# A change to a kernel

A Trainium2 kernel in raw Bass for eight cores. Each change is traced through the code before it is run; then its result is given, and at the end why.

## The inputs

From the reference program:

~~~python
kernel_name = 'mk_recurrent_d2_jaxref_r8_0ba7a1'
~~~

The reference program's inputs, by name, type and shape, before any split over the cores:

~~~text
L0_attn_x: float32 [4, 256, 512]
L0_attn_wq: float32 [512, 512]
L0_attn_wk: float32 [512, 512]
L0_attn_wv: float32 [512, 512]
L0_attn_wo: float32 [512, 512]
L0_ffn_gate_w: float32 [8, 512]
L0_ffn_gate_b: float32 [8]
L0_ffn_expert_w: float32 [8, 512, 512]
L0_ffn_expert_b: float32 [8, 512]
L1_attn_w_qkv: float32 [768, 512]
L1_attn_b_qkv: float32 [768]
L1_attn_w_dense: float32 [512, 512]
L1_attn_b_dense: float32 [512]
L1_ffn_router_w: float32 [4, 512]
L1_ffn_A: float32 [4, 16, 512]
L1_ffn_B: float32 [4, 512, 16]
~~~

## The kernel

This version passes the check below. Parts that the changes do not touch are left out, as marked.

~~~python
from collections import namedtuple
from contextlib import ExitStack
import numpy as np
import concourse.bass as bass
from concourse import mybir
from concourse.alu_op_type import AluOpType as ALU
F32 = mybir.dt.float32
F16 = mybir.dt.float16
BF16 = mybir.dt.bfloat16
U32 = mybir.dt.uint32
ACT = mybir.ActivationFunctionType
AX = mybir.AxisListType
CORES = 8
BATCH, SEQ, C = 4, 256, 512
P = 128
TILES = SEQ // P
CH = C // P
QT = (TILES, 1)
HEADS, HD = 32, 16
KV_HEADS = 8
GROUP = 4
PAIRS = GROUP // 2
GROUPS = HEADS // GROUP
BLK = 64
MAXROW = 3 * HD
# ... lines 26 to 29 left out
RANK, LORA = 16, 4
# ... lines 31 to 39 left out
LATE = W_QKV0 // 512
# ... lines 41 to 44 left out
SLOTS = 6
# ... lines 46 to 50 left out
def build(nc, a):
    ctx = ExitStack()
    with ctx:
# ... lines 54 to 63 left out
        w_b = sb("w_b", [P, 2, 512], F16)
# ... lines 65 to 72 left out
        ident16 = sb("ident16", [P, P], F16)
# ... lines 74 to 100 left out
        kT1 = w_all[:, LATE].rearrange("p a c (r n) -> p (a c) r n", r=2)
        qT1 = w_all[:, LATE + 1].rearrange("p a c (j n) -> p (a c) j n", j=PAIRS)[:, :, :, 0:P]
        qmT = sb("qmT", [P, PAIRS, SEQ], F16)
        p32 = sb("p32", [P, 4 * 512])
# ... lines 105 to 123 left out
        first = sb("first", [P, 1], mybir.dt.int32)
# ... lines 125 to 127 left out
        chosenT = sb("chosenT", [EXPERTS, SEQ], F16)
# ... lines 129 to 134 left out
        mid = sb("mid", [P, LORA * RANK])
        mid16 = sb("mid16", [P, 2, LORA * RANK], F16)
        midT = sb("midT", [P, P], F16)
# ... lines 138 to 140 left out
        psT = ps("psT", [P, 512])
        psO = ps("psO", [P, 512])
        tT = psT[:, :].bitcast(F16)
        o_ps = psO[:, 0:TILES * GROUP * (HD + 1)].rearrange("p (t h v) -> p t h v", t=TILES, h=GROUP)
        both = """x_in xn bn mv var rstd xt_ps xt_hi xt_lo proj small rope v_hi v_lo qk_hi qk_again qk_lo cleared logits top top_at top_f
            attn at_ps at_hi at_lo out th gated weighed"""
        one = """const x_32 x_out w_hi w_lo ones made masks rot cosx swap flags
# ... lines 148 to 154 stand in the diff
        pieces, until = [], {}
        def block_of(e):
            return (e + LATE) % EXPERTS
        def weight(name, dst, src, at, width):
            step = SLOT // width
            for c in range(0, CH, step):
                pieces.append((dst[:, :, c:c + step, at:at + width], src[c // step]))
            until[name] = len(pieces)
        def small_weight(name, dst, src):
            pieces.append((dst, src))
            until[name] = len(pieces)
        for part in range(3):
            weight(f"qkv0_{part}", w_all[:, part], a["w_qkv0"][part], 0, 512)
            if part == 0:
                small_weight("small", w_small[:], a["w_small"])
        for e in range(EXPERTS):
            weight(f"exp{e}", w_all[:, block_of(e)], a["w_exp"][e], 0, 512)
        weight("o0", w_o0, a["w_o0"], 0, C)
# ... lines 173 to 180 stand in the diff
            return i if i < SLOTS + EXTRA else (i - SLOTS - EXTRA) % SLOTS
        def piece_ahead(i):
            return i - SLOTS - EXTRA if i < 2 * SLOTS + EXTRA else i - SLOTS
        def slot_at(n):
            if n < SLOTS:
                return slots[:, n, :]
            half, n = (late[0], n - SLOTS) if n < SLOTS + 2 else (late[1], n - SLOTS - 2)
            return half[:, SLOT * n:SLOT * (n + 1)]
        def piece(i):
            dst, src = pieces[i]
# ... lines 191 to 195 left out
        def halves(n):
            return n - WHOLE
# ... lines 198 to 200 left out
        split_by = [until["exp0"] + k for k in range(2 * GROUPS + 2)]
        class Pieces:
            count = WHOLE
            def until(self, up_to):
# ... lines 205 to 212 left out
        def stacked(l, part, lo, hi):
            src = heads(rot, lo, hi)
            return src.unsqueeze(2).broadcast_to([P, KV_HEADS, 2, HD]) if l == 1 and part == 1 else src
# ... lines 216 to 222 left out
        def maxima_before(n):
            return 3 * min(n, GROUPS) + 2 * max(n - GROUPS, 0)
        def score_banks(l):
            return 3 if l == 0 else 2
        start_pe = [("turn", 0, 0), ("keep_warm", 2), ("queries0", 0), ("turn", 0, 1), ("queries0", 1), ("proj", 0, 1, 0), ("small", 0), ("proj", 0, 0, 1),
                    ("proj", 0, 1, 1), ("ranks",), ("proj", 0, 0, 2)]
        start_act = [("turn", 0, 0), ("turn", 0, 1), ("weights", 4), ("natural",), ("proj", 0, 0, 0), ("weights", 5), ("stack", 0, 0, 0), ("proj", 0, 1, 0), ("weights", 7),
                     ("stack", 0, 1, 0), ("proj", 0, 0, 1), ("stack", 0, 0, 1), ("proj", 0, 1, 1), ("stack", 0, 1, 1), ("proj", 0, 0, 2), ("weights", 8)]
        start_dve = [("turn", 0, 0), ("flags",), ("turn", 0, 1), ("weights", 4), ("proj", 0, 0, 0), ("natural",), ("weights", 5), ("again", 0, 0), ("proj", 0, 1, 0),
                     ("small", 0), ("choose", 0), ("weights", 6), ("proj", 0, 0, 1), ("weights", 7), ("again", 1, 0), ("proj", 0, 1, 1), ("ranks",),
                     ("again", 0, 1), ("again", 1, 1), ("proj", 0, 0, 2), ("weights", 8)]
# ... lines 234 to 246 stand in the diff
        def on_pe(x):
            return x[0] not in OFF_PE
        def out0_bank(t):
# ... lines 250 to 253 left out
        START_BANK = {("queries0", 0): 2, ("queries0", 1): 2, ("turn", 0, 0): 0, ("turn", 0, 1): 1, ("proj", 0, 0, 0): 2, ("proj", 0, 1, 0): 4, ("small", 0): 3, ("proj", 0, 0, 1): 5, ("proj", 0, 1, 1): 6,
                      ("ranks",): 2, ("proj", 0, 0, 2): 1, ("keep_warm", 2): 6}
        BETWEEN_BANK = {("turn", 1, 1): 5, ("keep_warm", 4): 0, ("proj", 1, 1, 0): 6, ("turn", 1, 0): 0, ("proj", 1, 1, 1): 1, ("proj", 1, 0, 1): 2, ("queries", 0): 5,
                        ("proj", 1, 1, 2): 6, ("keys", 0): 0, ("small", 1): 5, ("out0", 0): 2, ("out0", 1): 1, ("out0_rest", 0): 2, ("out0_rest", 1): 1,
                        ("y", 0): 4, ("y", 1): 3, ("gate", 0): 4, ("gate", 1): 3}
        def program(job, start, run0, between, run1):
            for x in start:
                job(START_BANK.get(x, 0), *x)
            run0(turns(0))
            for x in between:
                job(BETWEEN_BANK.get(x, 0), *x)
            run1(turns(1))
# ... lines 266 to 271 stand in the diff
        def turned_chunk(l):
            return psW[:, 0:P * TILES] if l == 0 else psT[:, K_AT // 2:K_AT // 2 + P * QT[l]]
        def queries(x, pair):
            return qT[x.group % 2][:, pair, :] if x.layer == 0 else qT1[:, x.group, pair, :]
        def keys(x, pair):
            return kT[x.group % 2][:, pair, :, :] if x.layer == 0 else kT1[:, x.group, :, :]
# ... lines 278 to 280 left out
        def exact_place(x):
            at, w = (0, 3 * 512) if x.layer == 0 else (2 * 512 * (x.group % 2), 2 * 512)
            return p32[:, at:at + w]
# ... lines 284 to 289 left out
        def low_place(x):
            if x.layer == 0 and x.group % 2 == 1:
                return w_o1[:].rearrange("p i c n -> p (i c n)")[:, 0:3 * 512]
# ... lines 293 to 299 stand in the diff
        def last_low(x):
            return max(x.n - 1, 0) if x.layer == 0 else max(GROUPS, x.n - 1)
        def last_in_place(x):
# ... lines 303 to 306 left out
        def _(sp):
            for t in range(TILES):
                sp.dma_start(x0[:, t, :], a["x"][:, t, :]).then_inc(s[f"x_in{t}"], 16)
            for i in range(N):
                if i == WHOLE:
                    sp.dma_start(const[:], a["const"]).then_inc(s["const"], 16)
                if i >= SLOTS + EXTRA:
                    if piece_ahead(i) < WHOLE:
                        sp.wait_ge(s["proj0"], TILES)
                    else:
                        sp.wait_ge(s["w_lo"], halves(piece_ahead(i) + 1))
# ... lines 318 to 322 left out
        def _(pool):
# ... lines 324 to 338 left out
            def clear(l):
                for t in range(TILES):
                    pool.memset(ks[l][:, t, :, MAXROW:FLAG], 1.0)
                    last = pool.memset(ks[l][:, t, :, FLAG + 1:BLK], 0.0)
                for t in range(QT[l]):
                    pool.memset(qs[l][:, t, :, MAXROW:FLAG], 0.0)
                    last = pool.memset(qs[l][:, t, :, FLAG + 1:BLK], 0.0)
                last.then_inc(s[f"cleared{l}"], 1)
            def clear_keys():
                pool.wait_ge(s["expert"], UNITS)
                pool.memset(w_all[:, LATE].rearrange("p a c n -> p (a c n)").bitcast(F32), 0.0).then_inc(s["off_diag"], 1)
            clear(0)
            pool.iota(iota, [[int(XS), SEQ]], base=0, channel_multiplier=0, allow_small_or_imprecise_dtypes=True)
# ... lines 352 to 358 left out
            def job(_, kind, *at):
                if kind == "var":
                    rms(1, *at)
                elif kind == "clear":
                    clear(*at)
                elif kind == "stack":
                    l, t, part = at
                    if l == 0:
                        m = number0(t, part)
                        lo, hi = 512 * m, 512 * (m + 1)
                    else:
                        m, lo, hi = PROJ1[t, part]
                    pool.wait_ge(s[f"qk_hi{l}"], m + 1)
                    dst, src, low = stacks(l, t, part), stacked(l, part, lo, hi), (2 if part == 1 else 1) * HD
# ... lines 373 to 379 stand in the diff
                    pool.wait_ge(s["chosen_T"], 1)
                pool.tensor_tensor(low_place(x)[:, 0:w], exact_place(x)[:, 0:w], high_place(x)[:, 0:w],
                                   ALU.subtract).then_inc(s["p_lo"], 1)
# ... lines 383 to 395 left out
        def _(act):
            so_far = Pieces()
            def split(up_to):
                for i in so_far.until(up_to):
                    act.wait_ge(*staged(i))
                    if i == until[f"exp{EXPERTS - 1}"]:
                        act.wait_ge(s["w_lo"], halves(SLOTS + EXTRA))
                    if i == until[f"exp{EXPERTS - LATE - 1}"]:
                        act.wait_ge(s["v_ps"], TILES)
                    dst, src = piece(i)
                    act.activation(dst[:, 0], src, ACT.Copy, scale=WS).then_inc(s["w_hi"], 1)
            def job(bank, kind, *at):
                ps = bank_of[bank]
                half = ps.bitcast(F16)
                if kind in ("weights", "high"):
                    split(*at)
                elif kind == "turn":
                    l, t = at
                    act.wait_ge(s[f"xt_ps{l}"], done(l, t))
                    if l == 0:
                        act.activation(x32T[:, :, t * P:(t + 1) * P], ps.rearrange("p (c n) -> p c n", c=CH),
                                       ACT.Copy, scale=XS * WS).then_inc(s["x_32"], 1)
                    act.activation(xT[:, 0, :, t * P:(t + 1) * P], ps.rearrange("p (c n) -> p c n", c=CH),
                                   ACT.Copy, scale=XS).then_inc(s[f"xt_hi{l}"], 1)
                elif kind == "proj":
                    l, t, part = at
                    if l == 0 and part < 2:
# ... lines 423 to 428 left out
                        act.activation(dst2[:, :, 1], src2[:, :, 0], ACT.Copy, scale=rope0[:, t, 2:3]).then_inc(s["rot"], 1)
                    elif l == 0:
                        act.wait_ge(s["v_ps"], t + 1)
                        act.activation(vs[0][:, t, :, 0:HD], heads(ps, 0, 512), ACT.Copy, scale=OUT).then_inc(s["v_hi0"], 1)
                    elif part == 1:
                        act.wait_ge(s["cosx"], PROJ1[t, part][0] + 1)
                        act.activation(vs[1][:, t, :, 0:HD], heads(ps, 128, 256), ACT.Copy, scale=OUT).then_inc(s["v_hi1"], 1)
                elif kind == "stack":
# ... lines 437 to 444 left out
                    act.activation(dst[..., 0:HD], stacked(l, part, lo, hi), ACT.Copy).then_inc(s[f"qk_hi{l}"], 1)
                    if l == 1:
                        j = 1 if part == 1 else 2
                        act.activation(dst[..., j * HD:(j + 1) * HD], stacked(l, part, lo, hi), ACT.Copy).then_inc(s["qk_again1"], 1)
                elif kind == "gather" and at[0] == 0:
                    act.wait_ge(s["gather"], 1)
                    for c in range(CH):
                        last = act.activation(xs[0][c][:], psBW[:, c // 2, SEQ * (c % 2):SEQ * (c % 2 + 1)], ACT.Copy)
                    last.then_inc(s["xs_hi"], 1)
                elif kind == "chosen":
                    act.wait_ge(s["chosen_T"], 1)
                    act.activation(permT[:], half[:, 0:TILES * SEQ].rearrange("p (t n) -> p t n", t=TILES), ACT.Copy, scale=XS * WS).then_inc(s["permT"], 1)
                    act.activation(chosenT[:], half[0:EXPERTS, TILES * SEQ:(TILES + 1) * SEQ], ACT.Copy, scale=XS).then_inc(s["chosenT"], 1)
                elif kind == "natural":
                    act.wait_ge(s["xn0"], TILES)
                    act.activation(x_nat[:, 0], xn[:], ACT.Copy, scale=XS).then_inc(s["nat_hi"], 1)
                elif kind == "split_y":
                    t, = at
                    act.wait_ge(s["mixed"], UNITS - 1 + t)
                    act.activation(y_split[:, 0, t, :], ffn[:, t, :], ACT.Copy, scale=OUT).then_inc(s["y_hi"], 1)
                elif kind == "choose" and at[0] == 1:
                    act.wait_ge(s["r_bias"], 1)
                    act.activation(r_exp[:], logits[1][:, 0, 0:LORA], ACT.Exp, bias=r_bias[:, 0:1]).then_inc(s["r_exp"], 1)
                elif kind == "gate":
                        t, = at
                        act.wait_ge(s["y_ps"], done(1, t))
                        act.activation(th[:, t, :], ps, ACT.Tanh, scale=0.5 * OUT).then_inc(s["th0"], 1)
                elif kind == "queries" and at[0] == 0:
                    act.wait_ge(s["queries1"], 1)
# ... lines 474 to 486 stand in the diff
            def turned(x):
                turned_queries_of(x)
                turned_keys_of(x)
            def turned_queries_of(x):
                act.wait_ge(s["t1"], x.n + 1)
                act.activation(qT[x.group % 2][:], turned_queries(x.layer), ACT.Copy).then_inc(s["q_t"], 1)
            def turned_keys_of(x):
                if x.n > 1:
                    act.wait_ge(s["st"], x.n - 1)
                dst, src = kT[x.group % 2], tT[:, K_AT:K_AT + PAIRS * SEQ].rearrange("p (j n) -> p j n", j=PAIRS)
                act.activation(dst[BLK:P, :, 1, :], src[BLK:P], ACT.Copy).then_inc(s["k_low"], 1)
            def with_maxima(x):
                act.wait_ge(s["t2"], x.n + 1)
                act.activation(qmT[:, :, 0:P * QT[x.layer]], turned_queries(x.layer), ACT.Copy).then_inc(s["qm_t"], 1)
            def softmax(x, part):
                n, w = x.n, score_banks(x.layer)
                scale = HD ** -0.5 if x.layer == 0 else 1.0 / HD
                src = scores_place(x).rearrange("p a n -> p (a n)")
                if part == 0:
# ... lines 506 to 508 left out
                    act.activation(high_place(x), src, ACT.Exp, scale=scale).then_inc(s["p_hi"], 1)
                else:
                    if n:
# ... lines 512 to 518 stand in the diff
                act.activation(aT[l][:, 0, c, :], turned_chunk(l), ACT.Copy, scale=XS).then_inc(s[f"at_hi{l}"], 1)
            def run0(these):
                turned(these[0])
                job(3, "gather", 0)
                turned(these[1])
                job(6, "proj", 0, 1, 2)
# ... lines 525 to 537 left out
                    split(split_by[2 * k + 3])
                split(until["kv1"])
                job(0, "split_y", 0)
                split(until["q1"])
# ... lines 542 to 548 stand in the diff
                        softmax(these[k - 1], 0)
                    if k < GROUPS:
                        with_maxima(these[k])
                    if k:
# ... lines 553 to 559 stand in the diff
            act.activation(r_bias[:], minus_half[:, 0:1], ACT.Exp)
            program(job, start_act, run0, between_act, run1)
        @block.vector
        def _(dve):
# ... lines 564 to 567 left out
            def split(up_to):
                for i in so_far.until(up_to):
                    dst, src = piece(i)
                    dve.wait_ge(s["w_hi"], halves(i + 1))
                    dve.scalar_tensor_tensor(out=dst[:, 1], in0=src, scalar=WS, in1=dst[:, 0],
                                             op0=ALU.mult, op1=ALU.subtract).then_inc(s["w_lo"], 1)
# ... lines 574 to 599 left out
            def choose():
# ... lines 601 to 606 left out
            def slots_of(ps):
# ... lines 608 to 614 left out
                with nc.allow_low_precision(reason="a whole number up to 8"):
                    dve.tensor_reduce(first[:], early[:], AX.X, ALU.add).then_inc(s["first"], 1)
# ... lines 617 to 628 left out
            def router_logits(ps):
                dve.wait_ge(s["small1"], 1)
                dve.tensor_scalar(logits[1][:, 0, 0:LORA], ps[:, 0:LORA], OUT, None, ALU.mult).then_inc(s["logits1"], 1)
                dve.tensor_copy(mid[:], ps[:, LORA:LORA + LORA * RANK]).then_inc(s["mid_raw"], 1)
# ... lines 633 to 640 left out
            def gates():
# ... lines 642 to 654 left out
                dve.tensor_tensor(each, each, r_gate[:].unsqueeze(2).broadcast_to([P, LORA, RANK]), ALU.mult).then_inc(s["mid"], 1)
                dve.wait_ge(s["mid"], 1)
                dve.tensor_copy(mid16[:, 0, :], mid[:]).then_inc(s["mid_hi"], 1)
                dve.wait_ge(s["mid_hi"], 1)
                dve.tensor_tensor(mid16[:, 1, :], mid[:], mid16[:, 0, :], ALU.subtract).then_inc(s["mid_lo"], 1)
# ... lines 660 to 669 left out
            def late_values(l, t, ps, lo, hi):
# ... lines 671 to 673 left out
            def job(bank, kind, *at):
# ... lines 675 to 720 left out
                elif kind == "proj":
# ... lines 722 to 728 left out
                    if l == 1:
                        n_h, half = KV_HEADS if part == 1 else HEADS // 2, HD // 2
# ... lines 731 to 761 left out
                elif kind == "gate":
# ... lines 763 to 779 left out
                elif kind == "queries" and at[0] == 1:
                    dve.wait_ge(s["queries1"], 2)
                    dve.tensor_copy(qT1[:, GROUPS // 2:GROUPS, :, :],
# ... lines 783 to 792 stand in the diff
                                             op0=ALU.add, op1=ALU.mult).then_inc(s["gated1"], 1)
                elif kind == "out1":
                    dve.wait_ge(s["gated1"], 1)
# ... lines 796 to 801 left out
            def k_turned(x):
# ... lines 803 to 805 left out
                dst, src = kT[x.group % 2], tT[:, K_AT:K_AT + PAIRS * SEQ].rearrange("p (j n) -> p j n", j=PAIRS)
                dve.tensor_copy(dst[0:BLK, :, 0, :], src[0:BLK]).then_inc(s["k_t"], 1)
            def maxima(x, lo=0, hi=3):
                at, first, q = maxima_before(x.n), GROUP * x.group, qs[x.layer]
                for j in range(lo, min(hi, score_banks(x.layer))):
                    dve.wait_ge(s["s_ps"], at + j + 1)
                    if x.layer == 0 and j == 0:
                        out, src = q[:, 0, first:first + GROUP, MAXROW], psS[:, at % 2, :].rearrange("p (h k) -> p h k", h=GROUP)
                    else:
                        pair = j - (x.layer == 0)
                        out = q[:, QT[x.layer] - 1, first + PAIRS * pair:first + PAIRS * (pair + 1), MAXROW]
                        src = psS[:, (at + j) % 2, :].rearrange("p (h k) -> p h k", h=PAIRS)
                    dve.tensor_reduce(out, src, AX.X, ALU.max, negate=True).then_inc(s["s_max"], 1)
            def outputs(x):
                l, g, n = x
                w = QT[l]
                if n:
                    dve.wait_ge(s[f"attn{(n - 1) // GROUPS}"], (n - 1) % GROUPS + 1)
                dve.wait_ge(s["pv"], n + 1)
                dve.reciprocal(recip[:, 0:w], o_ps[:, 0:w, :, HD]).then_inc(s["recip"], 1)
                dve.wait_ge(s["recip"], n + 1)
                if g % 2 == 0 and g:
                    dve.wait_ge(s[f"at_ps{l}"], g // 2)
                at = GROUP * HD * (g % 2)
                dst = attn[l][:, :, at:at + GROUP * HD].rearrange("p t (h d) -> p t h d", d=HD)
                dve.tensor_tensor(dst, o_ps[:, 0:w, :, 0:HD], recip[:, 0:w].unsqueeze(3).broadcast_to([P, w, GROUP, HD]),
                                  ALU.mult).then_inc(s[f"attn{l}"], 1)
            def low_rest(x):
                lo, hi = low_share(x), 512 * score_banks(x.layer)
                dve.wait_ge(s["p32"], x.n + 1)
                dve.wait_ge(s["pv"], last_low(x))
                dve.tensor_tensor(low_place(x)[:, lo:hi], exact_place(x)[:, lo:hi], high_place(x)[:, lo:hi],
                                  ALU.subtract).then_inc(s["p_lo_rest"], 1)
            def chunk_lo(x):
                l, c = x.layer, x.group // 2
                dve.wait_ge(s[f"at_hi{l}"], c + 1)
                dve.scalar_tensor_tensor(out=aT[l][:, 1, c, :], in0=turned_chunk(l), scalar=XS, in1=aT[l][:, 0, c, :],
                                         op0=ALU.mult, op1=ALU.subtract).then_inc(s[f"at_lo{l}"], 1)
# ... lines 844 to 846 left out
            def run0(these):
# ... lines 848 to 853 left out
                dve.wait_ge(s["first"], 1)
                loaded.append(dve.value_load(first[0:1, 0:1], min_val=1, max_val=EXPERTS))
                for k in range(GROUPS):
                    if k + 1 < GROUPS:
                        maxima(these[k + 1], 0, 2)
                    else:
                        chunk_lo(these[k - 2])
# ... lines 861 to 863 left out
                    if k > 2 and k % 2 == 1 and k + 1 < GROUPS:
                        chunk_lo(these[k - 2])
                    if k + 2 < GROUPS:
                        k_turned(these[k + 2])
                    if k == 0:
                        job(6, "proj", 0, 1, 2)
                    split(split_by[2 * k + 2 - (k == 0)])
                    if k + 1 == GROUPS:
                        split(until["kv1"])
                    job(0, "expert", k)
                    if k:
                        outputs(these[k - 1])
                low_rest(these[GROUPS - 1])
                job(0, "split_y", 0)
                job(7, "expert", EXPERTS)
                outputs(these[GROUPS - 1])
                job(0, "split_y", 1)
                chunk_lo(these[GROUPS - 1])
# ... lines 882 to 903 stand in the diff
                dve.memset(kT[i][BLK:P, :, 0, :], 0.0)
                dve.memset(kT[i][0:BLK, :, 1, :], 0.0)
            for l in range(2):
# ... lines 907 to 909 left out
            dve.tensor_copy(ident16[:], ident32)
# ... lines 911 to 921 left out
        def _(pe):
# ... lines 923 to 929 left out
            def product(out, lhs, t, w, lo, start=True, part=(0, STEPS)):
                at = slice(t * P, (t + 1) * P)
                steps = [(c, i, j) for c in range(CH) for i, j in ((0, 0), (0, 1), (1, 0))]
                for c, i, j in steps[slice(*part)]:
# ... lines 934 to 954 left out
            def turn_q(x):
                q, g, w = qs[x.layer], x.group, QT[x.layer]
                for j in range(PAIRS):
                    for t in range(w):
                        h = GROUP * g + 2 * j
                        at = (j * w + t) * P
                        last = pe.transpose(tT[:, at:at + P], q[:, t, h:h + 2, :].rearrange("p h k -> p (h k)"), ident16[:])
                return last
            def turn_qk(x):
# ... lines 964 to 969 left out
                if n > 1:
                    pe.wait_ge(s["qm_t"], n - 1)
                turn_q(x)
                for t in range(TILES):
                    for j in range(PAIRS):
                        at, h = K_AT + j * SEQ + t * P, GROUP * g + 2 * j
                        last = pe.transpose(tT[:, at:at + P], ks0[:, t, h:h + 2, :].rearrange("p h k -> p (h k)"), ident16[:])
                last.then_inc(s["t1"], 1)
            def scores(x, lo=0, hi=3):
                l, k, n = x
                used = maxima_before(n)
# ... lines 981 to 989 stand in the diff
                    if u > 1:
                        pe.wait_ge(s["s_max"], u - 1)
                    bank = psS[:, u % 2, :]
                    if l == 0 and i == 0:
                        pe.matmul(bank.rearrange("p (h k) -> p h k", h=GROUP), identb[:], mask_qk[:].unsqueeze(1).broadcast_to([P, GROUP, P]),
                                  start=True, stop=False, skip_group_check=True)
                        for j in range(PAIRS):
                            last = pe.matmul(bank[:, 2 * P * j:2 * P * (j + 1)].rearrange("p (h k) -> p h k", h=2), queries(x, j)[:, 0:P],
                                             keys(x, j)[:, :, 0:P], start=False, stop=True, skip_group_check=True)
                        last.then_inc(s["s_ps"], 1)
                    else:
                        j = i - (l == 0)
                        bank = bank.rearrange("p (h k) -> p h k", h=2)
                        pe.matmul(bank[:, :, P:SEQ], identb[:], mask_qk[:].unsqueeze(1).broadcast_to([P, 2, P]), start=True, stop=False,
                                  skip_group_check=True)
                        pe.matmul(bank, queries(x, j)[:, P * (QT[l] - 1):P * QT[l]], keys(x, j), start=False, stop=True,
                                  skip_group_check=True).then_inc(s["s_ps"], 1)
            def scores_t(x):
                l, k, n = x
                pe.wait_ge(s["qm_t"], n + 1)
                if n:
                    pe.wait_ge(s["p32"], last_in_place(x))
                place = scores_place(x)
                for bank in ((3, 4, 5) if l == 0 else ((3, 4), (5, 0))[k % 2]):
                    free(bank)
                if l == 0:
                    for j in range(PAIRS):
                        out = place[:, j, :].rearrange("p (h q) -> p h q", h=2)
                        pe.matmul(out[:, :, 0:P], identb[:], mask_kq[:].unsqueeze(1).broadcast_to([P, 2, P]), start=True, stop=False,
                                  skip_group_check=True)
                        for h in range(2):
                            pe.matmul(out[:, h, :], keys(x, j)[:, h, 0:P], qmT[:, j, :], start=False, stop=True, skip_group_check=True)
                else:
                    for j in range(PAIRS):
                        for h in range(2):
                            pe.matmul(place[:, 0, P * (2 * j + h):P * (2 * j + h + 1)], keys(x, j)[:, h, 0:P], qmT[:, j, 0:P],
                                      start=True, stop=True, skip_group_check=True)
                bank = place[:, 2 - l, :]
                at = P * (QT[l] - 1)
                pe.matmul(bank.rearrange("p (h q) -> p h q", h=GROUP), identb[:],
                          mask_kq[:].unsqueeze(1).broadcast_to([P, GROUP, P]), start=True, stop=False, skip_group_check=True)
                for j in range(PAIRS):
                    for h in range(2):
                        last = pe.matmul(bank[:, P * (2 * j + h):P * (2 * j + h + 1)], keys(x, j)[:, h, P:SEQ],
                                         qmT[:, j, at:at + P], start=False, stop=True, skip_group_check=True)
                last.then_inc(s["st"], 1)
            def values(x):
                l, g, n = x
                pe.wait_ge(s["p_lo"], n + 1)
                if low_share(x) < 512 * score_banks(l):
                    pe.wait_ge(s["p_lo_rest"], SHARED.index(n) + 1)
                if g == 0:
                    pe.wait_ge(s[f"v_lo{l}"], TILES)
                free(6)
                if n:
                    pe.wait_ge(s[f"attn{(n - 1) // GROUPS}"], (n - 1) % GROUPS + 1)
                for h in range(GROUP):
                    v = GROUP * g + h if l == 0 else g
                    for i in range(QT[l]):
                        t = i + TILES - QT[l]
                        for kt in range(t + 1):
                            if l == 0:
                                at = SEQ * h + P * t if kt == 0 else GROUP * SEQ + P * h
                            else:
                                at = 512 * kt + P * h
                            pe.matmul(o_ps[:, i, h, :], high_place(x)[:, at:at + P], vs[l][:, kt, v, 0:HD + 1], start=kt == 0, stop=False,
                                      skip_group_check=True)
                            pe.matmul(o_ps[:, i, h, 0:HD], high_place(x)[:, at:at + P], vs[l][:, kt, v, HD + 1:VW], start=False, stop=False,
                                      skip_group_check=True)
                            last = pe.matmul(o_ps[:, i, h, :], low_place(x)[:, at:at + P], vs[l][:, kt, v, 0:HD + 1], start=False,
                                             stop=kt == t, skip_group_check=True)
                last.then_inc(s["pv"], 1)
            def turn_chunk(x):
                l, g, _ = x
                if l == 0:
                    free(0)
                    held[0] = s["at_lo0"], g // 2 + 1
                elif g > 1:
                    pe.wait_ge(s[f"at_lo{l}"], g // 2)
                pe.wait_ge(s[f"attn{l}"], g + 1)
                for t in range(QT[l]):
                    last_ = pe.transpose(turned_chunk(l)[:, t * P:(t + 1) * P], attn[l][:, t, :], ident32)
                last_.then_inc(s[f"at_ps{l}"], 1)
            def taken(kind, *at):
                if kind == "turn":
                    return s[f"xt_lo{at[0]}"], done(*at)
                if kind == "small":
                    return (s["logits0"], TILES) if at[0] == 0 else (s["mid_raw"], 1)
                if kind == "proj":
                    l, t, part = at
                    if l == 1:
                        return (s["v_lo1"], done(1, t)) if part == 1 else (s["rope1"], PROJ1[t, part][0] + 1)
                    return (s["v_lo0"], t + 1) if part == 2 else (s["rope0"], number0(t, part) + 1)
# ... lines 1083 to 1089 stand in the diff
                    return s["gated0"], done(1, at[0])
                if kind == "queries0":
                    return s["rope0"], 1
                if kind == "ranks":
# ... lines 1094 to 1098 left out
                return s[{"chosen": "chosenT", "mid": "midT", "delta": "gated1", "out1": "weighed1"}[kind]], 1
            held = {}
            def free(bank):
                if bank in held:
                    pe.wait_ge(*held.pop(bank))
            def job(bank, kind, *at, lo=0, hi=STEPS):
# ... lines 1105 to 1107 left out
                half = ps.bitcast(F16)
                if lo == 0 and kind != "out0_rest" and (kind, *at) != ("queries0", 1):
                    free(bank)
                if hi == STEPS and kind not in ("out0", "keep_warm") and (kind, *at) != ("queries0", 0):
                    held[bank] = taken(kind, *at)
                if kind == "gather":
                    free((4, 0)[at[0]])
                    held[(4, 0)[at[0]]] = taken(kind, *at)
                if kind == "turn":
# ... lines 1117 to 1121 left out
                elif kind == "small":
                    l, = at
                    pe.wait_ge(s["w_lo"], halves(until["small"]))
# ... lines 1125 to 1128 left out
                    last_.then_inc(s[f"small{l}"], 1)
                elif kind == "proj":
                    l, t, part = at
                    if l == 0:
                        if part:
                            for at_lo, at_hi, late_ in ((0, STEPS // 2, 1), (STEPS // 2, STEPS, 0)):
                                if lo <= at_lo and at_hi <= hi:
                                    pe.wait_ge(s["w_lo"], halves(until[f"qkv0_{part}"] - late_))
# ... lines 1137 to 1143 left out
                    else:
                        w, row, b_at, w_at = (256, B_KV, 0, 512) if part == 1 else (256, B_Q, 128 * part, 128 * part)
                        pe.wait_ge(s["w_lo"], halves(until["kv1" if part == 1 else "q1"]))
# ... lines 1147 to 1190 left out
                elif kind == "expert":
                    u, = at
                    pe.wait_ge(s["w_lo"], halves(until[f"exp{min(u, EXPERTS - 1)}"]))
# ... lines 1194 to 1197 left out
                elif kind == "y":
                    t, = at
                    pe.wait_ge(s["w_lo"], halves(until["bias"]))
                    pe.wait_ge(s["chosenT"], 1)
                    pe.wait_ge(s["permT"], 1)
                    pe.wait_ge(s["p32"], GROUPS)
# ... lines 1204 to 1211 left out
                elif kind == "out0":
                    t, = at
                    pe.wait_ge(s["w_lo"], halves(until["o0"]))
                    pe.wait_ge(s["at_lo0"], CH - 1)
                    pe.wait_ge(s["s_max"], maxima_before(GROUPS))
# ... lines 1217 to 1223 left out
                elif kind == "queries":
# ... lines 1225 to 1228 left out
                    for j in range(HEADS // 4):
                        h = HEADS // 2 * hf + 2 * j
                        last_ = pe.transpose(half[:, j * P:(j + 1) * P], qs[1][:, 0, h:h + 2, :].rearrange("p h k -> p (h k)"), ident16[:])
                    last_.then_inc(s["queries1"], 1)
                elif kind == "keys":
# ... lines 1234 to 1236 left out
                    for h in range(KV_HEADS // 2):
                        for t in range(TILES):
                            last_ = pe.transpose(half[:, h * SEQ + t * P:h * SEQ + (t + 1) * P],
                                                 ks1[:, t, KV_HEADS // 2 * hf + h].rearrange("p r k -> p (r k)"), ident16[:])
# ... lines 1241 to 1250 stand in the diff
                        last_ = pe.matmul(ps, midT[0:(P, P // 2)[j], :], w_b[0:(P, P // 2)[j], j, :], start=j == 0, stop=j == 1)
                    last_.then_inc(s["delta"], 1)
                elif kind == "out1":
                    pe.wait_ge(s["w_lo"], halves(until["o1"]))
                    pe.wait_ge(s["at_lo1"], hi // 3)
# ... lines 1256 to 1259 left out
            def run0(these):
                job(6, "proj", 0, 1, 2, hi=STEPS // 2)
# ... lines 1262 to 1265 left out
                pe.wait_ge(s["first"], 1)
                loaded.append(pe.value_load(first[0:1, 0:1], min_val=1, max_val=EXPERTS))
# ... lines 1268 to 1270 left out
                job(6, "proj", 0, 1, 2, lo=STEPS // 2)
                for k in range(GROUPS):
                    pe.wait_ge(s["s_max"], maxima_before(k + 1))
# ... lines 1274 to 1276 left out
                    turn_q(these[k]).then_inc(s["t2"], 1)
# ... lines 1278 to 1281 left out
                    if k > 2 and k % 2 == 1:
                        turn_chunk(these[k - 2])
                    scores_t(these[k])
# ... lines 1285 to 1291 left out
                    if k:
                        values(these[k - 1])
                job(7, "expert", EXPERTS)
                values(these[GROUPS - 1])
                job(out0_bank(0), "out0", 0)
                turn_chunk(these[GROUPS - 1])
                job(y_bank(1), "y", 1)
# ... lines 1299 to 1335 stand in the diff
                add_row(bank_of[bank], B_O)
            def job_or_rest(bank, kind, *at):
                job(bank, kind, *at, lo=STEPS - 3 if kind == "out1" else 0)
            program(job_or_rest, start_pe, run0, between_pe, run1)
def kernel(**inputs):
# ... lines 1341 to 1343 left out
    rows = np.arange(W_QKV1).reshape(KV_HEADS, GROUP + 2, HD)
# ... lines 1345 to 1357 left out
    shared = {
        "w_small": chunks(np.concatenate([v["L0_ffn_gate_w"], v["L1_ffn_router_w"], v["L1_ffn_A"].reshape(-1, C)])),
        "w_qkv0": np.stack([whole(v["L0_attn_wq"]), whole(v["L0_attn_wk"]), whole(v["L0_attn_wv"])]),
        "bias": bias,
        "w_exp": np.stack([whole(w) for w in v["L0_ffn_expert_w"]]),
# ... lines 1363 to 1370 left out
    for core in range(CORES):
        b, half = divmod(core, TILES)
# ... lines 1373 to 1389 left out
~~~

## The check

Each version is built for the chip and then run in the instruction-level simulator with its race detector on. The run must end, and the outputs must be finite and agree with the reference within bounds. A version can fail by a data race, a semaphore race, a deadlock, NaN or inf, wrong values, a read of memory that it has not written, or a refusal by the build. The simulator fills memory that was never written with NaN and refuses most reads of bytes that still belong to an earlier tile.

## Change 1, to the kernel above

~~~diff
--- before.py
+++ after.py
@@ -148,7 +148,7 @@
             mid_raw chosen chosen_T chosenT permT ranks place slot_of early first perm upper nat_hi nat_lo gather xs_hi xs_lo sel twice apart mine ffn_in expert mixed y_hi y_lo y_ps resid
             t1 q_t k_t s_ps s_max t2 qm_t st p32 p_hi p_lo p_lo_rest pv recip ident k_low
             r_bias r_exp r_first r_sel r_eg r_sum r_rec r_gate mid mid_hi mid_lo mid_ps midT delta v_ps final
-            queries1 keys1 q_in k_in off_diag"""
+            queries1 keys1 q_in k_in k_first k_rest p32_first off_diag"""
         names = one.split() + [n + l for n in both.split() for l in "01"] + [f"staged{i}" for i in range(SLOTS + EXTRA)]
         s = {n: ctx.enter_context(nc.semaphore("s_" + n)) for n in names}
         block = ctx.enter_context(nc.Block())
@@ -173,8 +173,8 @@
         small_weight("bias", bias[:], a["bias"])
         weight("kv1", w_qkv1, a["w_kv1"], 512, 256)
         weight("q1", w_qkv1, a["w_q1"], 0, 512)
+        small_weight("b", w_b[:], a["w_b"])
         weight("o1", w_o1, a["w_o1"], 0, C)
-        small_weight("b", w_b[:], a["w_b"])
         N = len(pieces)
         late = [w_o0[:].rearrange("p a c n -> p (a c n)").bitcast(F32), w_qkv1[:].rearrange("p a c n -> p (a c n)").bitcast(F32)]
         def slot_no(i):
@@ -234,13 +234,14 @@
         start_pool = [("stack", 0, 0, 0), ("stack", 0, 1, 0), ("stack", 0, 0, 1), ("stack", 0, 1, 1)]
         between_pe = [("out0_rest", 1), ("y", 0), ("out0_rest", 0), ("turn", 1, 1), ("keep_warm", 4), ("proj", 1, 1, 0), ("proj", 1, 1, 1), ("turn", 1, 0),
                       ("proj", 1, 1, 2), ("proj", 1, 0, 1), ("queries", 0), ("keys", 0), ("small", 1)]
-        between_act = [("gate", 1), ("gate", 0), ("turn", 1, 1), ("high", until["o1"] - 1), ("stack", 1, 1, 0), ("turn", 1, 0), ("stack", 1, 1, 1), ("proj", 1, 1, 1),
-                       ("stack", 1, 1, 2), ("stack", 1, 0, 1), ("proj", 1, 0, 1), ("queries", 0), ("keys", 0), ("high", N)]
+        between_act = [("gate", 1), ("gate", 0), ("high", N), ("turn", 1, 1), ("stack", 1, 1, 0), ("turn", 1, 0), ("stack", 1, 1, 1), ("proj", 1, 1, 1),
+                       ("stack", 1, 1, 2), ("stack", 1, 0, 1), ("proj", 1, 0, 1), ("queries", 0), ("keys", 0)]
         between_dve = [("gate", 1), ("weigh", 1), ("resid", 1), ("var", 1), ("gate", 0), ("norm1", 1), ("weights", until["q1"]), ("turn", 1, 1), ("weigh", 0), ("resid", 0), ("var", 0),
-                       ("proj", 1, 1, 0), ("norm1", 0), ("proj", 1, 1, 1), ("turn", 1, 0), ("proj", 1, 1, 2), ("late_values", 1), ("proj", 1, 0, 1), ("late_values", 0), ("keys", 0), ("small", 1)]
+                       ("proj", 1, 1, 0), ("norm1", 0), ("proj", 1, 1, 1), ("turn", 1, 0), ("proj", 1, 1, 2), ("late_values", 1), ("proj", 1, 0, 1), ("weights", until["b"]), ("late_values", 0), ("keys", 0), ("small", 1)]
         between_pool = [("clear", 1), ("var", 1), ("var", 0), ("stack", 1, 1, 0), ("stack", 1, 1, 1), ("stack", 1, 1, 2), ("stack", 1, 0, 1)]
-        beside1 = {0: [(6, "keys", 1), (0, "queries", 1)], 2: [(0, "choose", 1)], GROUPS - 2: [(0, "gates"), (0, "weights", until["o1"])], GROUPS - 1: [(0, "weights", N)],
-                   GROUPS: [(3, "mid"), (1, "delta")]}
+        beside_pe = {0: [(6, "keys", 1), (0, "queries", 1)], 5: [(7, "mid")]}
+        beside_act = {0: [(6, "keys", 1)], 3: [(0, "choose", 1)], 5: [(7, "mid")], 8: [(1, "delta")]}
+        beside_dve = {0: [(6, "keys", 1), (0, "queries", 1)], 1: [(0, "weights", N - 1)], 2: [(0, "choose", 1)], 4: [(0, "gates")], 5: [(0, "weights", N)]}
         end = [(2, "out1"), (2, "add")]
         bank_of = [psW, psS[:, 0, :], psS[:, 1, :], psB[:, 0, :], psB[:, 1, :], psB[:, 2, :], psO[:], psT[:]]
         OFF_PE = ("gates", "add", "weights", "choose", "split_y", "late_values")
@@ -266,6 +267,7 @@
             for x in end:
                 job(*x)
         K_AT = PAIRS * SEQ
+        MID_AT = K_AT + 2 * P
         def turned_queries(l):
             w = P * QT[l]
             return tT[:, 0:PAIRS * w].rearrange("p (j n) -> p j n", j=PAIRS)
@@ -293,7 +295,7 @@
             if x.group % 2 == 0:
                 return p_lo[:, 0:512 * score_banks(x.layer)]
             return kT[0][:].rearrange("p j r n -> p (j r n)")
-        SHARED = (GROUPS - 1, TILES * GROUPS - 1)
+        SHARED = (GROUPS - 1, TILES * GROUPS - 2, TILES * GROUPS - 1)
         def low_share(x):
             w = 512 * score_banks(x.layer)
             return w if x.n not in SHARED else w // 2
@@ -373,7 +375,10 @@
                     pool.tensor_tensor(dst[..., low:low + HD], src, dst[..., 0:HD], ALU.subtract).then_inc(s[f"qk_lo{l}"], 1)
             def low_parts(x):
                 w = low_share(x)
-                pool.wait_ge(s["p32"], x.n + 1)
+                if x.n == SHARED[-1]:
+                    pool.wait_ge(s["p32_first"], 1)
+                else:
+                    pool.wait_ge(s["p32"], x.n + 1)
                 if last_low(x):
                     pool.wait_ge(s["pv"], last_low(x))
                 else:
@@ -474,13 +479,18 @@
                     act.activation(qT1[:, 0:GROUPS // 2, :, :], half.rearrange("p (g j n) -> p g j n", j=PAIRS, n=P),
                                    ACT.Copy).then_inc(s["q_in"], 1)
                 elif kind == "keys":
-                    at = slice(at[0] * KV_HEADS // 2, (at[0] + 1) * KV_HEADS // 2)
-                    act.wait_ge(s["keys1"], at.start // (KV_HEADS // 2) + 1)
+                    first = at[0] * KV_HEADS // 2
+                    act.wait_ge(s["keys1"], at[0] + 1)
                     act.wait_ge(s["off_diag"], 1)
-                    act.activation(kT1[BLK:P, at, 1, :], half.rearrange("p (h n) -> p h n", n=SEQ)[BLK:P], ACT.Copy).then_inc(s["k_in"], 1)
+                    src = half.rearrange("p (h n) -> p h n", n=SEQ)[BLK:P]
+                    if at[0] == 0:
+                        act.activation(kT1[BLK:P, 0:2, 1, :], src[:, 0:2], ACT.Copy).then_inc(s["k_first"], 1)
+                        act.activation(kT1[BLK:P, 2:4, 1, :], src[:, 2:4], ACT.Copy).then_inc(s["k_in"], 1)
+                    else:
+                        act.activation(kT1[BLK:P, first:first + KV_HEADS // 2, 1, :], src, ACT.Copy).then_inc(s["k_rest"], 1)
                 elif kind == "mid":
                     act.wait_ge(s["mid_ps"], 1)
-                    act.activation(midT[:], half[:, 0:P], ACT.Copy).then_inc(s["midT"], 1)
+                    act.activation(midT[:], half[:, MID_AT:MID_AT + P], ACT.Copy).then_inc(s["midT"], 1)
                 elif kind == "delta":
                     act.wait_ge(s["delta"], 1)
                     act.activation(th[:, 1, :], ps, ACT.Tanh, scale=0.5 * OUT).then_inc(s["th1"], 1)
@@ -512,7 +522,12 @@
                         act.wait_ge(s["p_lo"], last_in_place(x))
                     if last_in_place(x) > SHARED[0]:
                         act.wait_ge(s["p_lo_rest"], sum(m < last_in_place(x) for m in SHARED))
-                    act.activation(exact_place(x), src, ACT.Exp, scale=scale).then_inc(s["p32"], 1)
+                    if n == SHARED[-1]:
+                        w = low_share(x)
+                        act.activation(exact_place(x)[:, 0:w], src[:, 0:w], ACT.Exp, scale=scale).then_inc(s["p32_first"], 1)
+                        act.activation(exact_place(x)[:, w:], src[:, w:], ACT.Exp, scale=scale).then_inc(s["p32"], 1)
+                    else:
+                        act.activation(exact_place(x), src, ACT.Exp, scale=scale).then_inc(s["p32"], 1)
             def chunk_hi(x):
                 l, c = x.layer, x.group // 2
                 act.wait_ge(s[f"at_ps{l}"], c + 1)
@@ -542,7 +557,7 @@
                 job(0, "split_y", 1)
                 chunk_hi(these[GROUPS - 1])
             def run1(these):
-                for x in beside1[0]:
+                for x in beside_act[0]:
                     job(*x)
                 for k in range(GROUPS + 1):
                     if k:
@@ -553,7 +568,7 @@
                         softmax(these[k - 1], 1)
                     if k > 2 and chunked(these[k - 3]):
                         chunk_hi(these[k - 3])
-                    for x in beside1.get(k, []) if k else []:
+                    for x in beside_act.get(k, []) if k else []:
                         job(*x)
                 chunk_hi(these[GROUPS - 1])
             act.wait_ge(s["masks"], 1)
@@ -783,10 +798,14 @@
                                     ps.bitcast(F16).rearrange("p (g j n) -> p g j n", j=PAIRS, n=P)).then_inc(s["q_in"], 1)
                 elif kind == "keys":
                     half = ps.bitcast(F16).rearrange("p (h n) -> p h n", n=SEQ)
-                    at = slice(at[0] * KV_HEADS // 2, (at[0] + 1) * KV_HEADS // 2)
-                    dve.wait_ge(s["keys1"], at.start // (KV_HEADS // 2) + 1)
+                    first = at[0] * KV_HEADS // 2
+                    dve.wait_ge(s["keys1"], at[0] + 1)
                     dve.wait_ge(s["off_diag"], 1)
-                    dve.tensor_copy(kT1[0:BLK, at, 0, :], half[0:BLK]).then_inc(s["k_in"], 1)
+                    if at[0] == 0:
+                        dve.tensor_copy(kT1[0:BLK, 0:2, 0, :], half[0:BLK, 0:2]).then_inc(s["k_first"], 1)
+                        dve.tensor_copy(kT1[0:BLK, 2:4, 0, :], half[0:BLK, 2:4]).then_inc(s["k_in"], 1)
+                    else:
+                        dve.tensor_copy(kT1[0:BLK, first:first + KV_HEADS // 2, 0, :], half[0:BLK]).then_inc(s["k_rest"], 1)
                 elif kind == "delta":
                     dve.wait_ge(s["th1"], 1)
                     dve.scalar_tensor_tensor(out=th[:, 1, :], in0=th[:, 1, :], scalar=1.0, in1=ps,
@@ -882,22 +901,22 @@
                 split(until["q1"] - 1)
             def run1(these):
                 maxima(these[0])
-                for k in range(GROUPS + 1):
+                for k in range(GROUPS):
                     if k + 1 < GROUPS:
                         maxima(these[k + 1])
-                    if 1 < k < GROUPS:
-                        outputs(these[k - 2])
+                    else:
+                        low_rest(these[GROUPS - 2])
                     if k > 2 and chunked(these[k - 3]):
                         chunk_lo(these[k - 3])
-                    if k == GROUPS:
-                        low_rest(these[GROUPS - 1])
-                        outputs(these[GROUPS - 2])
-                    if k < GROUPS:
-                        for x in beside1.get(k, []):
-                            job(*x)
+                    if k > 1:
+                        outputs(these[k - 2])
+                    for x in beside_dve.get(k, []):
+                        job(*x)
+                outputs(these[GROUPS - 2])
+                low_rest(these[GROUPS - 1])
+                chunk_lo(these[GROUPS - 3])
                 outputs(these[GROUPS - 1])
-                for x in beside1[GROUPS]:
-                    job(*x)
+                job(1, "delta")
                 chunk_lo(these[GROUPS - 1])
             dve.memset(ones[:], XS).then_inc(s["ones"], 1)
             for i in range(2):
@@ -981,9 +1000,14 @@
                 if l == 0:
                     pe.wait_ge(s["k_t"], n + 1)
                     pe.wait_ge(s["k_low"], n + 1)
-                elif k % (GROUPS // 2) == 0:
-                    pe.wait_ge(s["q_in"], k // (GROUPS // 2) + 1)
-                    pe.wait_ge(s["k_in"], 2 * (k // (GROUPS // 2) + 1))
+                elif k == 0:
+                    pe.wait_ge(s["q_in"], 1)
+                    pe.wait_ge(s["k_first"], 2)
+                elif k == 2:
+                    pe.wait_ge(s["k_in"], 2)
+                elif k == GROUPS // 2:
+                    pe.wait_ge(s["q_in"], 2)
+                    pe.wait_ge(s["k_rest"], 2)
                 for i in range(lo, min(hi, score_banks(l))):
                     u = used + i
                     free(1 + u % 2)
@@ -1083,7 +1107,7 @@
                 if kind == "expert":
                     return s["mixed"], at[0] + 1
                 if kind in ("queries", "keys"):
-                    return (s["q_in"], at[0] + 1) if kind == "queries" else (s["k_in"], 2 * (at[0] + 1))
+                    return (s["q_in"], at[0] + 1) if kind == "queries" else (s[("k_in", "k_rest")[at[0]]], 2)
                 if kind == "out0_rest":
                     return s["weighed0"], done(1, at[0])
                 if kind == "y":
@@ -1241,10 +1265,9 @@
                     last_.then_inc(s["keys1"], 1)
                 elif kind == "mid":
                     pe.wait_ge(s["mid_lo"], 1)
-                    pe.wait_ge(s["p32"], TILES * GROUPS - 1)
-                    pe.transpose(half[:, 0:P], mid16[:].rearrange("p a n -> p (a n)"), ident16[:]).then_inc(s["mid_ps"], 1)
+                    pe.transpose(half[:, MID_AT:MID_AT + P], mid16[:].rearrange("p a n -> p (a n)"), ident16[:]).then_inc(s["mid_ps"], 1)
                 elif kind == "delta":
-                    pe.wait_ge(s["w_lo"], halves(N))
+                    pe.wait_ge(s["w_lo"], halves(until["b"]))
                     pe.wait_ge(s["s_max"], maxima_before(TILES * GROUPS))
                     pe.wait_ge(s["midT"], 1)
                     for j in range(2):
@@ -1299,37 +1322,36 @@
             def run1(these):
                 pe.wait_ge(s["at_lo0"], CH)
                 scores(these[0])
-                for x in beside1[0]:
+                for x in beside_pe[0]:
                     job(*x)
-                for k in range(GROUPS + 1):
+                for k in range(GROUPS):
+                    pe.wait_ge(s["s_max"], maxima_before(these[k].n + 1))
+                    pe.wait_ge(s["qm_t"], these[k].n)
+                    if k > 4:
+                        pe.wait_ge(s["at_lo1"], (k - 3) // 2)
+                    free(7)
+                    turn_q(these[k]).then_inc(s["t2"], 1)
                     if k + 1 < GROUPS:
                         scores(these[k + 1])
-                    if k < GROUPS:
-                        pe.wait_ge(s["s_max"], maxima_before(these[k].n + 1))
-                        pe.wait_ge(s["qm_t"], these[k].n)
-                        if k > 4:
-                            pe.wait_ge(s["at_lo1"], (k - 3) // 2)
-                        free(7)
-                        turn_q(these[k]).then_inc(s["t2"], 1)
-                        scores_t(these[k])
-                    if k < GROUPS and k > 1:
-                        values(these[k - 2])
-                    if 0 < k < GROUPS:
-                        for x in beside1.get(k, []):
-                            job(*x)
-                    if k == GROUPS:
+                    else:
+                        out1_bias(*end[0])
                         job(*end[0], lo=0, hi=3)
                     if k > 2 and chunked(these[k - 3]):
+                        pe.wait_ge(s["qm_t"], these[k].n + 1)
                         turn_chunk(these[k - 3])
-                    if k == GROUPS - 2:
-                        out1_bias(*end[0])
-                mid, delta = beside1[GROUPS]
-                job(*mid)
+                    if k == 5:
+                        pe.wait_ge(s["qm_t"], these[k].n + 1)
+                    for x in beside_pe.get(k, []) if k else []:
+                        job(*x)
+                    scores_t(these[k])
+                    if k > 1:
+                        values(these[k - 2])
                 job(*end[0], lo=3, hi=6)
                 values(these[GROUPS - 2])
+                turn_chunk(these[GROUPS - 3])
+                job(1, "delta")
                 job(*end[0], lo=6, hi=STEPS - 3)
                 values(these[GROUPS - 1])
-                job(*delta)
                 turn_chunk(these[GROUPS - 1])
             def out1_bias(bank, _):
                 pe.wait_ge(s["s_max"], maxima_before(TILES * GROUPS))
~~~

### Trace

1. Hunks in order.
- Semaphores `k_first k_rest p32_first` are added.
- Piece `b` moves before `o1`.
- `("high", N)` moves to third place in `between_act`. `between_dve` gains `("weights", until["b"])`.
- `beside1` becomes per-engine `beside_pe`, `beside_act` and `beside_dve`. `mid` moves from bank 3 to bank 7 (psT).
- `MID_AT` = 512+256 = 768 (f16).
- `SHARED` = (7, 14, 15). Pool waits on `p32_first` for n=15.
- The ACT and DVE key copies for half 0 split in two. ACT `p32` splits for n=15.
- DVE and PE `run1` are reordered. `scores` gets new key waits, `taken` changes, and the PE waits of `mid` and `delta` change.

2. Semaphore count: the printed lists give about 80 single names, 30 doubled names (60) and 11 staged, so about 150. That is under the 256 on the core, of which some are reserved.

3. Does the piece order break staging? `late` cuts `w_o0` (2048 fp32) into two SLOTs, so SLOT is 1024. That gives kv1 one piece, q1 two, b one, o1 two, and bias is N-7. Piece N-1 waits for `w_lo` of `i - SLOTS` = N-7, and N-2 for N-8. DVE ends its run0 with `split(until["q1"] - 1)`, so N-4 pieces are done. Both o1 loads can therefore start before ACT's early `("high", N)` needs them, and that job cannot wait on itself.

4. ACT now writes the high half of `w_o1` early, and layer 0's odd groups keep low parts there (`low_place`). Could PE still be reading them in `values(these[7])`? ACT first runs `("gate", 1)`, which waits on `y_ps`. PE issues `("y", 1)` after `values(these[GROUPS - 1])`, and the TensorE page says matmuls complete in program order. The read has ended. Layer 1 uses `p_lo` and `kT[0]`, never `w_o1`.

5. Weight consumers: `delta` waits `until["b"]` = N-2, which DVE reaches in between. `out1` waits N, which DVE reaches at its k=5, while PE asks at k=7. Nothing DVE needs before k=5 lies behind that PE wait.

6. Keys. ACT and DVE each give one increment to `k_first` (groups 0, 1), `k_in` (2, 3) and `k_rest` (4 to 7). `scores` asks `k_first` 2 at k=0, `k_in` 2 at k=2, and `k_rest` 2 with `q_in` 2 at k=4; k=1 is covered by `k_first`. Each value is the total, so no other increment can stand in. `held[0]` for keys 0 is `k_in` 2, which follows both reads of bank 0 on both engines. The two readers are on partitions 0-63 and 64-127, different quadrants. `q_in` 1 is awaited by PE before it issues queries 1, so the second increment cannot precede that wait. ACT's list drops queries 1, and its printed branch handles only `at[0] == 0`.

7. psT, shared in layer 1 by turned queries (f16 0:256), the chunk (512:768) and mid (768:896). All is one bank, so ordering must be by bank.
- k=4: `turn_q(4)`, then `turn_chunk(1)` after `qm_t` 13, so ACT has left the bank.
- k=5: `turn_q` waits `at_lo1` 1, so ACT and DVE have finished with chunk 0. `mid` follows `qm_t` 14. `held[7]` becomes `midT` 1.
- k=6: `free(7)` waits `midT`, then `turn_q(6)`, then `turn_chunk(3)` after `qm_t` 15.
- k=7: `at_lo1` 2 precedes `turn_q(7)`; `scores_t(7)` takes `qm_t` 16.
- Tail: `turn_chunk(5)` needs `at_lo1` 2, and `turn_chunk(7)` needs 3.
Every PE write finds the readers gone. ACT's copy of mid reads the same offset that PE wrote.

8. Removed wait: `mid` loses `p32` 15. That guarded bank 3, which it no longer uses.

9. Does the `mid` chain deadlock? PE k=5 needs `mid_lo` from DVE's gates at k=4. DVE k=4 needs scores(5) (PE k=4), chunk 0 from ACT k=4, `outputs(2)` from `values(2)` (PE k=4), and r_exp from ACT k=3. ACT k=4 needs `st` of group 3 and `t2` of group 4, both already given by PE. ACT's mid at k=5 comes after `with_maxima(5)`, so PE's `qm_t` 14 is met first. No cycle is closed by the printed lines. The bodies of `choose` and most of `gates` are left out.

10. New PE order, first trip: `turn_q(0)` waits `s_max` 26 from `maxima(these[0])`, ahead of DVE's loop. Then scores(1) feeds `maxima(these[1])`. Middle trip k=6: `turn_chunk(3)` needs `attn1` 4, from DVE k=5's `outputs(3)`, whose `pv` came from PE k=5. Both progress.

11. Last trips. At k=7 PE has `s_max` 40, so `out1_bias` and `out1` may take bank 2. DVE k=7 runs `low_rest(these[6])`: `p32` 15 from ACT k=7, `pv` 13 from `values(4)` at PE k=6. Then `outputs(5)`. PE's `values(6)` needs `p_lo_rest` 2 and `attn1` 6, both given. `turn_chunk(5)` then raises `at_ps1` to 3, which DVE's `outputs(6)` needs (g//2 = 3); PE asks for `attn1` 7 only in `values(7)`, afterwards.

12. Tail: DVE `low_rest(7)` needs `p32` 16, which ACT gives at k=8 before `chunk_hi(5)`. `chunk_lo(5)` gives `at_lo1` 3 for out1 steps 6:9. ACT's delta at k=8 follows `chunk_hi(5)`, as PE's delta follows `turn_chunk(5)`. DVE's delta follows `outputs(7)`. Chunk 3 comes last on all three engines.

13. Low parts for n=15: ACT writes columns 0:512 of `exact_place` then increments `p32_first`; Pool reads exactly 0:512 (`low_share` 512). `high_place` was written by the earlier ACT instruction on a strict FIFO queue. DVE takes 512:1024 after `p32` 16. Both wait `pv` 14, the last reader of `kT[0]` being n=13. For n=14 both wait `pv` 13, freeing `p_lo` from n=12. `p_lo_rest` becomes 1, 2, 3, matching `SHARED.index(n) + 1`.

14. Could the local name `first` in DVE's `job` hide the tensor `first`? The printed uses of the tensor are in `slots_of` and `run0`, not in `job`. Some lines of `job` are left out.

15. Weighing: no fault was found. The riskiest new access is the mid transpose into psT beside live regions. `pe.wait_ge(s["qm_t"], these[k].n + 1)` at k=5 closes the earlier side, and `free(7)` on `midT` the later. The forecast is that the version passes; the remaining doubt lies in left-out aliases and job bodies.

Verdict before the run: it passes the check (chance of passing: 85 in 100).

### Result

The version passed the check. It also gave the right result on a Trainium2 chip.

## Why change 1 passed

A near version failed with a data race:

~~~text
PsumBankConflict: PSUM bank conflict (core 0): Activation READ(psT) and the earlier PE WRITE(psT) both use PSUM bank 6, partitions 0-31, and nothing orders them: the earlier instruction is PE instruction #1128 and engine Activation is only synchronized with PE instructions through #1127.
Prior Instruction I-2829 :  PE Matmult wait:S[s_mid_lo]>=1 out=[dt.float16@psT_set+768:[[1024, 128], [1, 128]]] in=[dt.float16@ident16_set:[[128, 128], [1, 128]], dt.float16@mid16_set:[[128, 128], [1, 128]]] start_tensor_calc=True stop_tensor_calc=True is_transpose=True tile_size=(128, 128) tile_position=(0, 0)  update:S[s_mid_ps]++1
[cut]
~~~

From that version to this one:

~~~diff
--- before.py
+++ after.py
@@ -240,6 +240,6 @@
                        ("proj", 1, 1, 0), ("norm1", 0), ("proj", 1, 1, 1), ("turn", 1, 0), ("proj", 1, 1, 2), ("late_values", 1), ("proj", 1, 0, 1), ("weights", until["b"]), ("late_values", 0), ("keys", 0), ("small", 1)]
         between_pool = [("clear", 1), ("var", 1), ("var", 0), ("stack", 1, 1, 0), ("stack", 1, 1, 1), ("stack", 1, 1, 2), ("stack", 1, 0, 1)]
-        beside_pe = {0: [(6, "keys", 1), (0, "queries", 1)], 6: [(7, "mid")]}
-        beside_act = {0: [(6, "keys", 1)], 3: [(0, "choose", 1)], 6: [(7, "mid")], 8: [(1, "delta")]}
+        beside_pe = {0: [(6, "keys", 1), (0, "queries", 1)], 5: [(7, "mid")]}
+        beside_act = {0: [(6, "keys", 1)], 3: [(0, "choose", 1)], 5: [(7, "mid")], 8: [(1, "delta")]}
         beside_dve = {0: [(6, "keys", 1), (0, "queries", 1)], 1: [(0, "weights", N - 1)], 2: [(0, "choose", 1)], 4: [(0, "gates")], 5: [(0, "weights", N)]}
         end = [(2, "out1"), (2, "add")]
@@ -1340,4 +1340,6 @@
                         pe.wait_ge(s["qm_t"], these[k].n + 1)
                         turn_chunk(these[k - 3])
+                    if k == 5:
+                        pe.wait_ge(s["qm_t"], these[k].n + 1)
                     for x in beside_pe.get(k, []) if k else []:
                         job(*x)
~~~

The riskiest place is `psT`, one PSUM bank that holds turned queries, a turned chunk and the `mid` transpose at `MID_AT`. The near version put `mid` at k=6, where PE had just issued `turn_chunk(these[3])` into that bank. ACT's `chunk_hi` for that chunk waits only for `at_ps1`, so it may read while `mid` writes other columns.

The message names the `mid` transpose (`psT_set+768`, wait `s_mid_lo`) as PE #1128 and says ACT is synchronized only through #1127. The cut reader must be `chunk_hi` for that chunk: of ACT's other reads of `psT` near it, `with_maxima` at k=6 has ended before PE passes `qm_t` 15, and the copy of `mid` waits for `mid_ps`. #1127 is then likely the chunk's single transpose, since `QT[1]` is 1.

The rule comes from the message and the Trainium skill's PSUM page: two engines on one bank and quadrant collide whatever the columns.

The passing version puts `mid` at k=5, where no chunk is turned. There, `pe.wait_ge(s["at_lo1"], (k - 3) // 2)` asks 1, and DVE gives that only after ACT's `at_hi1`, so both readers of chunk 0 have ended. The added `pe.wait_ge(s["qm_t"], these[k].n + 1)` asks 14, so ACT's read of the turned queries is over. In the near version k=6 got that wait from the chunk branch. Afterwards `free(7)` holds `turn_q` at k=6 until `midT`.

The trace in hindsight. The forecast was right. Step 7 decided it: it orders `psT` by bank and closes both sides of `mid` at k=5. Recounted, its waits hold: `at_lo1` 1, 1 and 2 at k=5, 6 and 7, and `qm_t` 13, 14, 15 and 16 at k=4 to 7.



Step 7 takes chunks as turned at k=4 and k=6 although `chunked` is left out. Step 3 infers SLOT, step 4 relies on the unseen `done`, and steps 9 and 14 rest on left-out bodies. The pass settles the deadlock doubt of step 9 and the name doubt of step 14 for the simulator; the chip's right result is separate evidence. Step 13's closing on a strict FIFO queue is the thinnest argument.

To carry over. When a transpose moves into a PSUM bank shared with other tiles, check at its exact loop trip that every earlier reader of the bank on another engine has finished, even at other columns, including readers of a tile that PE wrote just before.
